# A change to a kernel

A Trainium2 kernel in raw Bass for eight cores. Each change is traced through the code before it is run; then its result is given, and at the end why.

## The inputs

The reference program's inputs, by name, type and shape, before any split over the cores:

~~~text
L0_attn_x: float32 [1, 2048, 256]
L0_attn_w_qkv: float32 [256, 768]
L0_attn_w_o: float32 [256, 256]
L0_ffn_ln_w: float32 [256]
L0_ffn_ff_ln_w: float32 [256]
L0_ffn_wq: float32 [256, 2048]
L0_ffn_wk: float32 [256, 512]
L0_ffn_wv: float32 [256, 512]
L0_ffn_wo: float32 [2048, 256]
L0_ffn_gate_w: float32 [256, 8]
L0_ffn_w1: float32 [8, 256, 896]
L0_ffn_w3: float32 [8, 256, 896]
L0_ffn_w2: float32 [8, 896, 256]
~~~

## The kernel

This version passes the check below. Parts that the changes do not touch are left out, as marked.

~~~python
from contextlib import ExitStack
import concourse.bass as bass
import numpy as np
from concourse import mybir
F32 = mybir.dt.float32
F32R = mybir.dt.float32r
BF16 = mybir.dt.bfloat16
ALU = mybir.AluOpType
ACT = mybir.ActivationFunctionType
AX = mybir.AxisListType
NCORES = 8
P = 128
T = 2048
D = 256
DK = D // P
NT = T // P
CH = 512
NC = T // CH
TPC = CH // P
EPS = 1e-5
NEG = -1e38
OWN = T // NCORES
OWN_B = P // NCORES
OT = OWN // P
# ... lines 25 to 27 left out
HB, KVB, HDB = 16, 4, 128
SCALE_B = 1.0 / float(np.sqrt(HDB))
REP = HB // KVB
QROWS = P // REP
NJ = OWN // QROWS
SPAN = T // NJ
NE, TOPK, FF = 8, 2, 896
# ... lines 35 to 37 left out
def wait(eng, sem, value):
    if value > 0:
        eng.wait_ge(sem, value)
class Chain:
    def __init__(self, eng, sem):
        self.eng, self.sem, self.n = eng, sem, 0
    def link(self, ins):
        ins.then_inc(self.sem, 1)
        self.n += 1
        self.eng.wait_ge(self.sem, self.n)
# ... lines 48 to 50 left out
    def sem(self, name):
        return self.stack.enter_context(self.nc.semaphore(name))
    def keep(self, name, shape, dt=F32):
        return self.stack.enter_context(self.nc.sbuf_tensor(name, shape, dt))
def memory(nc, stack):
    def sb(name, shape, dt=F32):
        return stack.enter_context(nc.sbuf_tensor(name, shape, dt))
    def ps(name, shape):
# ... lines 59 to 68 left out
        last = nc.vector.bn_stats(core.stats[:, t, :], src(t))
    chain.link(last)
    for t in range(tiles):
        last = nc.vector.bn_aggr(core.mv[:, t, :], core.stats[:, t, :])
# ... lines 73 to 88 left out
GROUPS = [(i, g) for i in range(NC) for g in range(NG)]
# ... lines 90 to 97 left out
NSB = 3
# ... lines 99 to 106 left out
RING_STEPS = ("piece", "maxima", "outputs", "rows", "rotate", "project")
# ... lines 108 to 120 left out
class AttentionOrder:
# ... lines 122 to 129 left out
        self.now, self.mode, self.half = 0.0, "F", [0.0, 0.0]
        self.dve = self.act = 0.0
        self.freed = [0.0] * NRB
        self.use = 0
        self.exped, self.valued, self.copied, self.bounded, self.loaded = [], [], {}, {}, {}
# ... lines 135 to 143 left out
    def start(self, ready, mode, half=0):
# ... lines 145 to 147 left out
    def run(self, start, work, mode, half=0):
# ... lines 149 to 159 left out
    def bank(self):
        return self.freed[self.use % NRB]
    def step(self):
# ... lines 163 to 191 left out
        def urgency(one):
            start, what, engine = one
# ... lines 194 to 199 left out
        start, what, _ = min(near, key=lambda one: (urgency(one), one[0]))
# ... lines 201 to 209 left out
    def do_side(self, start):
        bundle = self.side.pop(0)
        self.side_at += self.gap
        for step in bundle:
            self.steps.append(step)
            if step[0] == "rows":
                end = self.run(self.start(self.bank(), "F"), 0.44, "F")
# ... lines 217 to 219 left out
            elif step[0] == "rotate":
                end = self.run(self.start(self.bank(), "F"), 1.36, "F")
                self.dve = max(self.dve, end + self.LANDS) + 1.25
                self.take(self.dve + self.FREES)
            elif step[0] == "project":
                end = self.run(self.start(self.bank(), "F"), 1.37, "F")
# ... lines 226 to 237 left out
    def do_piece(self, start):
# ... lines 239 to 244 left out
        end = self.run(start, max(w, 2 * P) / 2400 + 0.017, "R", hh)
# ... lines 246 to 252 left out
    def do_maxima(self, start):
        n = min(n for n in self.bounded if n not in self.loaded)
        self.steps.append(("maxima", n))
        end = self.run(start, 0.12, "F")
# ... lines 257 to 259 left out
    def turn(self, start=None):
        n = self.turning.pop(0)
        self.steps.append(("outputs", n))
        end = self.run(self.start(max(self.bank(), self.copied[n]), "F"), 0.44, "F")
        self.dve = max(self.dve, end + self.LANDS) + 0.75
        self.take(self.dve + self.FREES)
    def do_score(self, start):
# ... lines 267 to 270 left out
        end = self.run(start, (CH - min(j * P, 2 * P)) / 2400 + 0.017 + (0.15 if kt >= TPC * GROUPS[n][0] else 0.0), "R", h % 2)
# ... lines 272 to 280 left out
    def do_values(self, start):
# ... lines 282 to 285 left out
        end = self.run(start, 4 * (CH - j * P) / 2400 + 0.03, "C")
# ... lines 287 to 292 left out
def stage_attention_a(core, x_in, wa_in, cos_in, sin_in, ident_in, consts, masks, mask_q, x, V, O_all, qk_a):
# ... lines 294 to 296 left out
    at = {step: r for r, step in enumerate(s for s in steps if s[0] in RING_STEPS)}
    pick, mask_k = masks
    with ExitStack() as st:
        sb, psum = memory(nc, st)
# ... lines 301 to 324 left out
        shift = sb("fr_shift", [P, NT, 1])
        w = p[:].rearrange("p n h q -> p (n h q)")[:, 0:DK * W].rearrange("p (k n) -> p k n", k=DK)
        ring = psum("ring_aa", [P, NRB, CH])
        ps = psum("ps_aa", [P, NSB, CH])
        po = psum("po_aa", [P, CH])
        x_loaded = [core.sem(f"fr_x_loaded{c}") for c in range(NC)]
        ident_loaded, const_loaded, w_loaded = (core.sem(f"fr_{n}_loaded") for n in ("ident", "const", "w"))
        tab_loaded = core.sem("fr_tab_loaded")
        set_up, chained, rooted = core.sem("fr_set_up"), core.sem("fr_chained"), core.sem("fr_rooted")
        shifted, normed, hi_done = (core.sem(f"fr_{n}") for n in ("shifted", "normed", "hi_done"))
# ... lines 335 to 344 left out
        exped, valued, o_copied, inverted = (core.sem(f"aa_{n}") for n in ("exped", "valued", "o_copied", "inverted"))
# ... lines 346 to 367 left out
        with nc.Block() as block:
            @block.sync
            def _(sp):
# ... lines 371 to 430 left out
            def _(pool):
# ... lines 432 to 448 left out
                def add(c, kind):
                    m = spread(c, kind)
                    for half in range(2):
                        wait_freed(pool, ("rotate", c, kind, half))
                    wait(pool, r_high, m)
                    wait(pool, r_low, m)
                    nc.gpsimd.tensor_tensor(r[:, 0, :], turn[:, 0, :], turn[:, 1, :], ALU.subtract).then_inc(summed, 1)
                    nc.gpsimd.tensor_tensor(r[:, 1, :], turn[:, 2, :], turn[:, 3, :], ALU.add).then_inc(summed, 1)
# ... lines 457 to 465 left out
            def _(pe):
# ... lines 467 to 492 left out
                def project(c, b):
                    bank = take(("project", c, b))
                    for tt in range(2):
                        s = slice((2 * b + tt) * P, (2 * b + tt + 1) * P)
                        for dk in range(DK):
                            last = three_products(nc, bank[:, tt * D:(tt + 1) * D], hT_hi[:, dk, s], hT_lo[:, dk, s],
                                                  w_hi[:, dk, 2 * D:W], w_lo[:, dk, 2 * D:W], dk == 0, dk == DK - 1)
                    last.then_inc(filled(("project", c, b)), 1)
# ... lines 501 to 516 left out
                def outputs(n):
# ... lines 518 to 539 left out
                def values(u):
                    n, i, g, kt, _, c0 = unit_of(u)
# ... lines 542 to 561 left out
            def _(act):
                def root(c0, c1):
                    act.wait_ge(chained, 2 if c0 == 0 else 6)
                    nc.scalar.activation(rstd[:, c0 * TPC:c1 * TPC, :], mv[:, c0 * TPC:c1 * TPC, 1:2], ACT.Sqrt,
                                         bias=core.eps[:]).then_inc(rooted, 1)
                def norm(c):
                    if c:
                        return
                    act.wait_ge(shifted, 1)
# ... lines 571 to 575 left out
                def rows(c, dk):
                    wait_filled(act, ("rows", c, dk))
                    if c:
                        wait_filled(act, ("project", c - 1, 1))
# ... lines 580 to 585 left out
                def project(c, b):
                    wait_filled(act, ("project", c, b))
                    t0 = c * TPC + 2 * b
                    nc.scalar.activation(V[:, t0:t0 + 2, :, 0:HDA],
                                         bank_of(("project", c, b)).rearrange("p (t h d) -> p t h d", t=2, h=HA),
                                         ACT.Copy).then_inc(free(("project", c, b)), 1)
                def score(u, h):
                    n, i, g, kt, _, c0 = unit_of(u)
# ... lines 594 to 597 left out
                    nc.scalar.activation(p[:, u % NPU, h, c0:CH], ps[:, b % NSB, c0:CH], ACT.Exp, scale=SCALE_A).then_inc(exped, 1)
                def copy(n):
                    act.wait_ge(valued, FIRST_UNIT[n + 1])
                    if n:
                        wait_filled(act, ("outputs", n - 1))
# ... lines 603 to 609 left out
            def _(dve):
                chain = Chain(dve, chained)
                def spreads(c0, c1):
# ... lines 613 to 625 left out
                    dve.sem_inc(shifted, c1 - c0)
                    if c0 == 0:
                        dve.wait_ge(w_high, 1)
                        nc.vector.tensor_tensor(w_lo[:], w, w_hi[:], ALU.subtract).then_inc(w_low, 1)
                def rows(c, dk):
                    step = ("rows", c, dk)
                    dve.wait_ge(hi_done, c * DK + dk + 1)
                    nc.vector.tensor_tensor(hT_lo[:, dk, :], bank_of(step), hT_hi[:, dk, :], ALU.subtract).then_inc(free(step), 1)
                def rotate(c, kind, half):
# ... lines 635 to 640 left out
                    nc.vector.tensor_tensor(turn[:, 3 if half == 0 else 1, :], bank, sin[:], ALU.mult).then_inc(free(step), 1)
# ... lines 642 to 644 left out
                def piece(n, st, t, c, hh):
# ... lines 646 to 648 left out
                    top = mx[:, n % 2, (hh * 2 + st) * TPC + t, c:c + 1]
                    w = piece_width(i, t, c)
                    if c < i:
                        nc.vector.tensor_reduce(top, bank_of(step)[:, 0:w], axis=AX.X, op=ALU.max).then_inc(free(step), 1)
# ... lines 653 to 655 left out
                    nc.vector.tensor_tensor_reduce(masked[:, at[step] % NRB, 0:w], bank_of(step)[:, 0:w], mask_q[:, CH - w:CH], 1.0, NEG, ALU.add, ALU.max,
                                                   top).then_inc(free(step), 1)
# ... lines 658 to 665 left out
                def maxima(n):
# ... lines 667 to 672 left out
                    nc.vector.tensor_tensor(nmT_lo[:, n % 2, :], bank, nmT_hi[:, n % 2, :], ALU.subtract).then_inc(free(step), 1)
                def outputs(n):
# ... lines 675 to 677 left out
                    if n:
                        wait_freed(dve, ("outputs", n - 1))
                    bank = bank_of(step).rearrange("p (t h v) -> p t h v", t=TPC, v=VW)
                    nc.vector.reciprocal(orec[:], bank[:, :, :, HDA:VA]).then_inc(inverted, 1)
                    dve.wait_ge(inverted, n + 1)
                    dst = O_all[:, i * TPC:(i + 1) * TPC, g * GH * HDA:(g + 1) * GH * HDA].rearrange("p t (h d) -> p t h d", h=GH)
                    nc.vector.tensor_tensor(dst, bank[:, :, :, 0:HDA], orec[:].broadcast_to([P, TPC, GH, HDA]),
                                            ALU.mult).then_inc(free(step), 1)
                nc.vector.memset(core.eps[:], EPS).then_inc(set_up, 1)
# ... lines 687 to 692 left out
class OutputRows:
# ... lines 694 to 696 left out
    def __init__(self, core, O_all, x_in, wo_in):
        self.core, self.nc, self.O_all, self.x_in, self.wo_in = core, core.nc, O_all, x_in, wo_in
        rows = core.spare[:, 0:4 * TPC * D].rearrange("p (n t d) -> p n t d", n=4, t=TPC)
        self.x, self.R, self.xn = rows[:, 0:2, :, :], rows[:, 2, :, :], rows[:, 3, :, :]
        self.shift = core.shift
# ... lines 702 to 704 left out
        self.hi, self.lo, self.y_done = (core.sem(f"or_{n}") for n in ("hi", "lo", "y_done"))
# ... lines 706 to 719 left out
        for dk in range(DK):
# ... lines 721 to 723 left out
    def project(self, pe, c, py, tiles=range(TPC)):
        pe.wait_ge(self.lo, (c + 1) * DK)
        if c:
            pe.wait_ge(self.chained, (c - 1) * self.LINKS + self.ADDED_AT)
        pe.wait_ge(self.wo_low, 1)
        for t in tiles:
            s = slice(t * P, (t + 1) * P)
            for dk in range(DK):
                last = three_products(self.nc, py[:, t // 2, (t % 2) * D:(t % 2 + 1) * D], self.oT_hi[:, dk, s], self.oT_lo[:, dk, s],
                                      self.wo_hi[:, dk, :], self.wo_lo[:, dk, :], dk == 0, dk == DK - 1)
        if TPC - 1 in tiles:
            last.then_inc(self.y_done, 1)
# ... lines 736 to 738 left out
    def high_part(self, act, c, tr):
        act.wait_ge(self.turned, c + 1)
        wait(act, self.y_done, c)
        for dk in range(DK):
            self.nc.scalar.activation(self.oT_hi[:, dk, :], tr[:, dk, :], ACT.Copy).then_inc(self.hi, 1)
    def root(self, act, c, k):
        core = self.core
# ... lines 746 to 749 left out
        self.nc.scalar.activation(core.rstd[:], src, ACT.Sqrt, bias=core.eps[:]).then_inc(self.rooted, 1)
    def low_weights(self, dve):
        dve.wait_ge(self.wo_high, 1)
        self.nc.vector.tensor_tensor(self.wo_lo[:], self.wo, self.wo_hi[:], ALU.subtract).then_inc(self.wo_low, 1)
    def low_part(self, dve, c, tr):
        for dk in range(DK):
            dve.wait_ge(self.hi, c * DK + dk + 1)
            self.nc.vector.tensor_tensor(self.oT_lo[:, dk, :], tr[:, dk, :], self.oT_hi[:, dk, :], ALU.subtract).then_inc(self.lo, 1)
    def first_steps(self, dve, py):
        self.chain = Chain(dve, self.chained)
        self.steps = self.norms(dve, self.chain, 0, py)
        return self.steps
    def norms(self, dve, chain, c, py):
        nc, core, shift, R = self.nc, self.core, self.shift, self.R
# ... lines 764 to 768 left out
        dve.wait_ge(self.y_done, c + 1)
# ... lines 770 to 794 left out
def rotate_unit(nc, eng, name, u, bufs, sems, tables, dst):
    bank_of, sw, tc, ts = bufs
    bank = bank_of(u)
# ... lines 798 to 805 left out
    elif name == "sin":
        eng.wait_ge(swapped, u + 1)
        wait(eng, rotated, u - 1)
        nc.gpsimd.tensor_tensor(ts[:, u % 2, :], sw[:, u % 2, :], sin, ALU.mult).then_inc(sin_done, 1)
    elif name == "cos":
        eng.wait_ge(swapped, u + 1)
        wait(eng, rotated, u - 1)
        nc.vector.tensor_tensor(tc[:, u % 2, :], bank, cos, ALU.mult).then_inc(cos_done, 1)
    elif name == "sum":
# ... lines 815 to 819 left out
        eng.tensor_tensor(dst, *parts, ALU.add).then_inc(rotated, 1)
def stage_middle(core, out_rows, wkv_in, cos_in, sin_in, cos_q_in, sin_q_in, K, V, Q, hq, for_queries):
# ... lines 822 to 824 left out
    with ExitStack() as st:
        sb, psum = memory(nc, st)
        x, R, xn = out_rows.x, out_rows.R, out_rows.xn
# ... lines 828 to 838 left out
        py = psum("md_py", [P, 2, CH])
# ... lines 840 to 845 left out
        h_turned, h_hi, h_lo, hq_done = (core.sem(f"md_{n}") for n in ("h_turned", "h_hi", "h_lo", "hq_done"))
# ... lines 847 to 854 left out
        last = (NC - 2) % 2
# ... lines 856 to 866 left out
        def low_weights(eng, half):
            eng.wait_ge(w_high, 1)
            eng.tensor_tensor(by_bank(w_lo[:])[:, half::2, :], w[:, half::2, :], by_bank(w_hi[:])[:, half::2, :],
                              ALU.subtract).then_inc(w_low, 1)
        with nc.Block() as block:
            @block.sync
            def _(sp):
# ... lines 874 to 882 left out
                for c in range(NC):
# ... lines 884 to 895 left out
                    if 2 <= c + 1 < NC:
                        sp.wait_ge(rotated, c * KVB)
                        load_tables(c + 1)
                sp.wait_ge(rotated, (NC - 1) * KVB)
# ... lines 900 to 903 left out
            def _(pe):
                def turn_o(c):
                    wait(pe, h_lo, (c - 1) * DK)
                    out_rows.turn(pe, c, tr)
                def turn_h(c):
                    pe.wait_ge(normed, c + 1)
                    pe.wait_ge(out_rows.lo, min(c + 2, NC) * DK)
                    wait(pe, h_lo, c * DK)
# ... lines 912 to 952 left out
                for c in range(NC):
                    pe.wait_ge(h_lo, (c + 1) * DK)
# ... lines 955 to 968 left out
            def _(act):
                def high_h(c):
                    act.wait_ge(h_turned, c + 1)
                    wait(act, v_done, (c - 1) * TPC)
                    for dk in range(DK):
                        nc.scalar.activation(hT_hi[:, c % 2, dk, :], tr[:, dk, :], ACT.Copy,
                                             scale=core.wcol[:, 0, dk:dk + 1]).then_inc(h_hi, 1)
                def own(c):
                    act.wait_ge(h_lo, (c + 1) * DK)
# ... lines 978 to 988 left out
                def high_queries(i):
                    tile, _, loaded = for_queries[i]
                    act.wait_ge(loaded, 16)
                    act.wait_ge(out_rows.y_done, NC)
# ... lines 993 to 1036 left out
            def _(pool):
                def shift_x(c):
                    pool.wait_ge(chained, c * LINKS + ADDED_AT)
                    wait(pool, own_stored, c * 2 * TPC * 16)
                    nc.gpsimd.tensor_tensor(x_out[:], x[:, c % 2, :, :], out_rows.shift[:].broadcast_to([P, TPC, D]), ALU.add).then_inc(x_done, 1)
                pool.wait_ge(chained, SCALE_AT)
                nc.gpsimd.tensor_tensor(xn, R, core.rstd[:].broadcast_to([P, TPC, D]), ALU.mult).then_inc(normed, 1)
# ... lines 1044 to 1057 left out
            def _(dve):
                def low_queries(i):
                    dve.wait_ge(w_q_high, i + 1)
                    nc.vector.tensor_tensor(q_parts[i][1], for_queries[i][0], q_parts[i][0], ALU.subtract).then_inc(w_q_low, 1)
                def low_h(c):
                    for dk in range(DK):
                        dve.wait_ge(h_hi, c * DK + dk + 1)
                        nc.vector.scalar_tensor_tensor(hT_lo[:, c % 2, dk, :], tr[:, dk, :], core.wcol[:, 0, dk:dk + 1],
                                                       hT_hi[:, c % 2, dk, :], ALU.mult, ALU.subtract).then_inc(h_lo, 1)
# ... lines 1067 to 1070 left out
                for _ in range(4):
# ... lines 1072 to 1077 left out
                for c in range(NC):
                    cosine = lambda g: rotate_unit(nc, dve, "cos", c * KVB + g, bufs, rot, tables(c), None)
# ... lines 1080 to 1107 left out
def query_weights(core, wq_in, room):
    PIECES_Q = KVB
    PW = HB * HDB // PIECES_Q
    tiles = [room[:, i * DK * PW:(i + 1) * DK * PW].rearrange("p (k n) -> p k n", k=DK) for i in range(PIECES_Q)]
    return [(tile, wq_in[:, :, i * PW:(i + 1) * PW], core.sem(f"q_w_loaded{i}")) for i, tile in enumerate(tiles)]
def attention_b_plan():
# ... lines 1114 to 1119 stand in the diff
    return order, pieces
def stage_attention_b(core, K, V, Q, wob_in, gate_in, tri_in, w_first):
    nc = core.nc
    order, pieces = attention_b_plan()
    UNITS, NP = len(order), len(pieces)
    first = [min(k for k, piece in enumerate(pieces) if piece[0] == n) for n in range(UNITS)]
    end = first[1:] + [NP]
    BANKS, AHEAD, NPB, NPT, NU = 5, 2, 4, 4, 4
# ... lines 1128 to 1140 stand in the diff
        pT = sb("b_pT", [P, NPT, CH])
        mx = sb("b_mx", [P, NU, CH // P])
        bias = sb("b_bias", [P, NU])
        rsum = sb("b_rsum", [P, NU, CH // P])
        rrec = sb("b_rrec", [P, NU])
        o = sb("b_o", [P, 2, NJ, HDB])
# ... lines 1147 to 1151 left out
        ps = psum("b_ps", [P, BANKS, CH])
# ... lines 1153 to 1156 left out
        scored, piece_maxed, maxed, biased, exped = (core.sem(f"b_{n}") for n in ("scored", "piece_maxed", "maxed", "biased", "exped"))
        turned, copied, valued = core.sem("b_turned"), [core.sem(f"b_copied{i}") for i in range(2)], core.sem("b_valued")
        summed, inverted, o_out, o_turned, o_hi, o_lo = (core.sem(f"b_{n}") for n in ("summed", "inverted", "o_out", "o_turned", "o_hi", "o_lo"))
        y_done, y_out = core.sem("b_y_done"), core.sem("b_y_out")
        def width(k):
            return pieces[k][2] * P
        def ends_unit(k):
            return k + 1 in end
        def bank(use):
            return pt[:, turn_at[use] % 2, :]
        def parts(tile, u):
            return tile[:, :, u * P:(u + 1) * P].rearrange("p h (j r) -> p h j r", r=QROWS)
        def turned_view(g, u):
            return bank(("outputs", g, u)).rearrange("p (j h r) -> p h j r", h=REP, r=QROWS)
        with nc.Block() as block:
            @block.sync
            def _(sp):
# ... lines 1174 to 1177 left out
                for dst, src in ((core.gate, gate_in), (core.tri, tri_in)):
                    sp.dma_start(dst[:], src).then_inc(core.router_loaded, 16)
                sp.dma_start(core.spare[:].rearrange("p (f w) -> p f w", f=FT), w_first).then_inc(core.expert_loaded, 16)
                for g in range(2, KVB):
# ... lines 1182 to 1184 left out
            def _(pe):
                def scores(k):
                    n, k0, size = pieces[k]
                    g, j = order[n]
                    wait(pe, exped, k - BANKS + 1)
                    out = ps[:, k % BANKS, 0:width(k)]
# ... lines 1191 to 1196 left out
                def bank_free(use):
                    if turn_at[use] >= 2:
                        what, n, u = turns[turn_at[use] - 2]
# ... lines 1200 to 1208 stand in the diff
                    bank_free(use)
                    for i in range(pieces[k][2]):
                        last = nc.tensor.transpose(bank(use)[:, i * P:(i + 1) * P], p[:, k % NPB, i * P:(i + 1) * P], core.ident[:])
                    last.then_inc(turned, 1)
                def values(k):
# ... lines 1214 to 1216 left out
                    if k0 == 0:
                        wait(pe, o_out, n)
                    for i in range(size):
                        last = nc.tensor.matmul(po[:], pT[:, k % NPT, i * P:(i + 1) * P], V[:, k0 + i, g * HDB:(g + 1) * HDB],
                                                start=k0 + i == 0, stop=ends_unit(k) and i == size - 1, skip_group_check=True)
                    last.then_inc(valued, 1)
# ... lines 1223 to 1238 stand in the diff
                                                  wo_hi[:, g * REP + h, :], wo_lo[:, g * REP + h, :], h == 0, h == REP - 1)
                    last.then_inc(y_done, 1)
                for k in range(BANKS):
                    scores(k)
                for k in range(SLOTS_B):
                    if k < NP:
                        turn(k)
                    if k + BANKS < NP:
                        scores(k + BANKS)
                    if 0 <= k - 1 < NP:
                        values(k - 1)
                    for what, g, u in extras.get(k, ()):
# ... lines 1251 to 1257 stand in the diff
                    n = pieces[k][0]
                    i = k - first[n]
                    act.wait_ge(biased, n + 1)
                    wait(act, turned, k - NPB + 1)
                    wait(act, inverted, n - NU + 1)
                    nc.scalar.activation(p[:, k % NPB, 0:width(k)], ps[:, k % BANKS, 0:width(k)], ACT.Exp, bias=bias[:, n % NU:n % NU + 1],
                                         scale=SCALE_B, accum_out=rsum[:, n % NU, i:i + 1]).then_inc(exped, 1)
# ... lines 1265 to 1267 left out
                    nc.scalar.activation(pT[:, k % NPT, 0:width(k)], bank(("piece", k, 0))[:, 0:width(k)], ACT.Copy).then_inc(copied[k % 2], 1)
                def high_weights(g):
                    act.wait_ge(w_loaded[g % 2], 16 * (g // 2 + 1))
# ... lines 1271 to 1277 stand in the diff
                    exp(k)
                for k in range(SLOTS_B):
                    if k < NP and k % 2 == 0:
# ... lines 1281 to 1286 stand in the diff
                        if what == "outputs":
                            outputs(g, u)
            @block.gpsimd
            def _(pool):
                for g in range(KVB):
                    s = slice(g * REP, (g + 1) * REP)
                    pool.wait_ge(w_high, g + 1)
                    nc.gpsimd.tensor_tensor(wo_lo[:, s, :], wo[:, g % 2, :, :], wo_hi[:, s, :], ALU.subtract).then_inc(w_low, 1)
            @block.vector
            def _(dve):
                def maximum(k):
                    n, _, size = pieces[k]
                    u, i = n % NU, k - first[n]
                    dve.wait_ge(scored, k + 1)
                    nc.vector.tensor_reduce(mx[:, u, i:i + 1], ps[:, k % BANKS, 0:width(k)], axis=AX.X, op=ALU.max).then_inc(piece_maxed, 1)
                    if ends_unit(k):
                        dve.wait_ge(piece_maxed, k + 1)
                        nc.vector.tensor_reduce(bias[:, u:u + 1], mx[:, u, 0:i + 1], axis=AX.X, op=ALU.max, negate=True).then_inc(maxed, 1)
                        dve.wait_ge(maxed, n + 1)
                        if n >= NU:
                            dve.wait_ge(exped, end[n - NU])
                        nc.vector.tensor_scalar(bias[:, u:u + 1], bias[:, u:u + 1], SCALE_B, None, ALU.mult).then_inc(biased, 1)
# ... lines 1309 to 1312 left out
                def output(n):
                    g, j = order[n]
                    u = n % NU
                    dve.wait_ge(exped, end[n])
                    nc.vector.tensor_reduce(rrec[:, u:u + 1], rsum[:, u, 0:end[n] - first[n]], axis=AX.X, op=ALU.add).then_inc(summed, 1)
                    dve.wait_ge(summed, n + 1)
                    nc.vector.reciprocal(rrec[:, u:u + 1], rrec[:, u:u + 1]).then_inc(inverted, 1)
                    dve.wait_ge(inverted, n + 1)
                    dve.wait_ge(valued, end[n])
# ... lines 1322 to 1333 stand in the diff
                for k in range(SLOTS_B + 1):
                    if 0 <= k - 2 < NP and ends_unit(k - 2):
                        output(pieces[k - 2][0])
                    if k < NP and k % 2 == 1:
                        copy(k)
                    if k + BANKS < NP:
                        maximum(k + BANKS)
                    for what, g, u in extras.get(k, ()):
                        if what == "outputs":
# ... lines 1343 to 1349 stand in the diff
    STEPS = NE * FT
    with ExitStack() as st:
        sb, psum = memory(nc, st)
        xn = sb("e_xn", [P, OT, D])
        hT_hi = sb("e_hT_hi", [P, DK, OWN], F32R)
        hT_lo = sb("e_hT_lo", [P, DK, OWN], F32R)
# ... lines 1356 to 1362 stand in the diff
        s1, gu = (sb(f"e_{n}", [P, 2, OWN]) for n in ("s1", "gu"))
        g_hi = sb("e_g_hi", [P, GR, OWN], F32R)
        g_lo = sb("e_g_lo", [P, GR, OWN], F32R)
        ph = psum("e_ph", [P, 4, 2, OWN])
        py = psum("e_py", [P, 2, OT, CH])
        tr, pl = ph[:, 2, :, :], ph[:, 3, 0, 0:OT * NE]
# ... lines 1369 to 1375 stand in the diff
        ROUTE_LINKS = 11
        def loaded(n):
            return w[n // FT % LS][:, n % FT, :]
        def w13(w, half, dk):
            c0 = (half * DK + dk) * P
            return w[:, c0:c0 + P]
        def split_low(eng, n):
            eng.wait_ge(w_high, n + 1)
            eng.tensor_tensor(w_lo[:, n % HS, :], loaded(n), w_hi[:, n % HS, :], ALU.subtract).then_inc(w_low[n % 2], 1)
        with nc.Block() as block:
            @block.sync
            def _(sp):
                for e in range(1, NE):
# ... lines 1389 to 1391 left out
                sp.wait_ge(normed, 2)
                sp.dma_start(out, core.X[:]).then_inc(stored, 16)
# ... lines 1394 to 1414 stand in the diff
                    for half in range(2):
                        for dk in range(DK):
                            last = three_products(nc, ph[:, n % 4, half, :], w13(w_hi[:, n % HS, :], half, dk), w13(w_lo[:, n % HS, :], half, dk),
                                                  hT_hi[:, dk, :], hT_lo[:, dk, :], dk == 0, dk == DK - 1)
                    last.then_inc(mixed, 1)
                def multiply(n):
                    e, f = divmod(n, FT)
                    pe.wait_ge(g_low, n + 1)
                    if f == 0:
                        wait(pe, y_out, OT * (e - 1))
                    for t in range(OT):
                        s = slice(t * P, (t + 1) * P)
                        last = three_products(nc, py[:, e % 2, t, 0:D], g_hi[:, n % GR, s], g_lo[:, n % GR, s],
                                              w_hi[:, n % HS, W13:], w_lo[:, n % HS, W13:], f == 0, f == FT - 1)
# ... lines 1429 to 1434 stand in the diff
                    multiply(n)
            @block.scalar
            def _(act):
# ... lines 1438 to 1443 left out
                def silu(n):
                    act.wait_ge(mixed, n + 1)
                    wait(act, gated, n - 1)
                    nc.scalar.activation(s1[:, n % 2, :], ph[:, n % 4, 0, :], ACT.Silu).then_inc(silued, 1)
# ... lines 1448 to 1453 left out
                nc.scalar.activation(core.rstd[:, 0:OT, :], core.rstd[:, 0:OT, :], ACT.Sqrt, bias=core.eps[:]).then_inc(rooted, 1)
                split(1)
# ... lines 1456 to 1471 stand in the diff
                    if n + SA < STEPS:
                        split(n + SA)
                act.wait_ge(chained, RMS_LINKS + ROUTE_LINKS + LN_AT)
                nc.scalar.activation(core.rstd[:, 0:OT, :], core.mv[:, 0:OT, 1:2], ACT.Sqrt, bias=core.eps[:]).then_inc(rooted, 1)
            @block.gpsimd
            def _(pool):
                for n in range(1, STEPS, 2):
                    split_low(pool, n)
# ... lines 1480 to 1492 stand in the diff
                        nc.vector.tensor_tensor(gt[:, t, :, :], lj, le, ALU.is_gt)
                        last = nc.vector.tensor_tensor(eq[:, t, :, :], lj, le, ALU.is_equal)
                    chain.link(last)
                    for t in range(OT):
                        last = nc.vector.tensor_tensor(eq[:, t, :, :], eq[:, t, :, :], core.tri[:], ALU.mult)
                    chain.link(last)
# ... lines 1499 to 1509 stand in the diff
                    nc.vector.tensor_tensor(gu[:, n % 2, :], s1[:, n % 2, :], ph[:, n % 4, 1, :], ALU.mult).then_inc(gated, 1)
                def low_part(n):
                    dve.wait_ge(g_high, n + 1)
                    nc.vector.tensor_tensor(g_lo[:, n % GR, :], gu[:, n % 2, :], g_hi[:, n % GR, :], ALU.subtract).then_inc(g_low, 1)
                def output(e):
                    dve.wait_ge(multiplied, (e + 1) * FT)
                    wait(dve, y_out, OT * e)
                    for t in range(OT):
                        nc.vector.scalar_tensor_tensor(core.R[:, t, :], py[:, e % 2, t, 0:D], gates[:, t, e:e + 1], core.R[:, t, :],
                                                       ALU.mult, ALU.add).then_inc(y_out, 1)
                rms_norm_root(nc, chain, core, OT, lambda t: core.R[:, t, :], rooted, 1)
                for t in range(OT):
                    last = nc.vector.tensor_scalar(xn[:, t, :], core.R[:, t, :], core.rstd[:, t, :], None, ALU.mult)
                last.then_inc(normed, 1)
                split_low(dve, 0)
                dve.wait_ge(h_hi, DK)
# ... lines 1526 to 1534 stand in the diff
                        gate_tile(n + 1)
# ... lines 1536 to 1543 stand in the diff
                        output(e - 1)
                output(NE - 1)
                dve.wait_ge(y_out, OT * NE)
                layer_norm_root(nc, chain, core, OT, lambda t: core.R[:, t, :], rooted, 2)
                for t in range(OT):
                    last = nc.vector.tensor_scalar(xn[:, t, :], core.R[:, t, :], core.mv[:, t, 0:1], core.rstd[:, t, :], ALU.subtract, ALU.mult)
                chain.link(last)
                nc.vector.tensor_tensor(core.X[:], core.X[:], xn[:], ALU.add).then_inc(normed, 1)
def program(nc, x, ident, identb, pick, mask_q, mask_k, maskb, wcol, cos_a, sin_a, cos_b, sin_b, cos_q, sin_q, wa, woa, wkv, wq, wob,
            gate, tri, w_experts, out):
    with ExitStack() as root:
        core = Core(nc, root)
        qk_a = nc.dram_tensor("qk_a", [2, HA, 2, 2, FA, T], F32, kind="Internal").ap()
        core.X = core.keep("X_own", [P, OT, D])
        core.R = core.keep("R_own", [P, OT, D])
        core.ident = core.keep("ident", [P, P])
        core.identb = core.keep("identb", [P, P], BF16)
        masks = [core.keep(name, [P, 2, P], BF16) for name in ("pick", "mask_k")]
        mask_q_all = core.keep("mask_q", [P, CH], BF16)
        core.maskb = core.keep("maskb", [P, SPAN], BF16)
        core.wcol = core.keep("wcol", [P, 2, DK])
        core.eps = core.keep("eps", [P, 1])
        core.stats = core.keep("stats", [P, TPC, 6])
        core.mv = core.keep("mv", [P, TPC, 2])
        core.rstd = core.keep("rstd", [P, TPC, 1])
        core.shift = core.keep("shift", [P, TPC, 1])
        core.gate = core.keep("gate", [P, DK, NE])
        core.tri = core.keep("tri", [P, NE, NE])
        core.spare = core.keep("spare", [P, FT * WE])
        core.router_loaded, core.expert_loaded = core.sem("router_loaded"), core.sem("expert_loaded")
        consts = ((core.identb, identb), (masks[0], pick), (mask_q_all, mask_q), (masks[1], mask_k), (core.maskb, maskb), (core.wcol, wcol))
        with ExitStack() as st:
            sb, _ = memory(nc, st)
            O_then_Q = sb("O_then_Q", [P, NT * D])
            O_all = O_then_Q[:].rearrange("p (t d) -> p t d", t=NT)
            Q = O_then_Q[:].rearrange("p (g j h r) -> p g j h r", g=KVB, j=NJ, h=REP)
            out_rows = OutputRows(core, O_all, x, woa)
            V_a = core.spare[:, 0:NT * HA * VA].rearrange("p (t h d) -> p t h d", t=NT, h=HA)
            stage_attention_a(core, x, wa, cos_a, sin_a, ident, consts, masks, mask_q_all, O_all, V_a, O_all, qk_a)
            K = sb("K_b", [P, KVB, T])
            V = sb("V_b", [P, NT, KVB * HDB])
            with ExitStack() as st_q:
                sb_q, _ = memory(nc, st_q)
# ... lines 1587 to 1589 left out
            stage_attention_b(core, K, V, Q, wob, gate, tri, w_experts[0])
# ... lines 1591 to 1594 left out
def shape_constants(core):
# ... lines 1596 to 1606 left out
    twice = lambda tab: np.ascontiguousarray(np.repeat(tab[:, own][:, None, :], 2, axis=1))
# ... lines 1608 to 1612 left out
    at = np.arange(SPAN)
# ... lines 1614 to 1619 left out
    return dict(ident=np.eye(P, dtype=f), identb=np.eye(P, dtype=f).astype(bf), pick=by_half(np.eye(P)), mask_q=mask_q, mask_k=by_half(later.T), maskb=maskb,
                cos_a=np.tile(np.cos(ang_a).astype(f), (HA, 1)), sin_a=np.tile(np.sin(ang_a).astype(f), (HA, 1)),
                cos_b=cos_b, sin_b=sin_b, cos_q=twice(cos_b), sin_q=twice(sin_b), tri=np.ascontiguousarray(tri))
# ... lines 1623 to 1654 left out
~~~

## The check

Each version is built for the chip and then run in the instruction-level simulator with its race detector on. The run must end, and the outputs must be finite and agree with the reference within bounds. A version can fail by a data race, a semaphore race, a deadlock, NaN or inf, wrong values, a read of memory that it has not written, or a refusal by the build. The simulator fills memory that was never written with NaN and refuses most reads of bytes that still belong to an earlier tile. The race detector takes semaphore waits and drains, with what follows from them, as order. Queue order serves between TensorE's matmuls and transposes, except in the row-tile case below; on another engine it does not order a compute instruction's write after an earlier compute instruction's read, whatever the distance. It also counts as data races, when nothing orders them, two engines on one PSUM bank and 32-partition quadrant, reads included; two matmuls from different row tiles of one tiling mode into one bank and quadrant; and two Pool instructions in which different Q7 cores both read or both write the same 16 partitions, the cores being counted from each operand's start partition. A wait on an engine's compute instruction covers its earlier compute instructions. Most reads of SBUF or PSUM bytes last written under another tensor's name are refused, padding included.

## Change 1, to the kernel above

~~~diff
--- before.py
+++ after.py
@@ -1114,6 +1114,9 @@
     order = []
     for g in range(KVB):
         js = [j for a, b in zip(range(NJ // 2), range(NJ - 1, NJ // 2 - 1, -1)) for j in (a, b)]
+        if g == KVB - 1:
+            late, soon = range(NJ - 1, NJ // 2 - 1, -1), range(NJ // 2 - 1, -1, -1)
+            js = [j for some in (late, soon) for j in some][::-1]
         order += [(g, j) for j in (js if g % 2 == 0 else js[::-1])]
     tiles = lambda j: (j + 1) * SPAN // P
     pieces = [(n, k0, min(CH // P, tiles(j) - k0)) for n, (g, j) in enumerate(order) for k0 in range(0, tiles(j), CH // P)]
@@ -1128,13 +1131,21 @@
     extras = {}
     for g in range(KVB):
         last = end[(g + 1) * NJ - 1] - 1
-        for at, what in ((last + 2, ("outputs", g, 0)), (last + 3, ("outputs", g, 1)), (last + 5, ("project", g, 0))):
+        half = end[g * NJ + NJ // 2 - 1] - 1
+        if g < KVB - 1:
+            plan = ((last + 2, ("outputs", g, 0)), (last + 3, ("outputs", g, 1)), (last + 5, ("project", g, 2)))
+        else:
+            plan = ((half + 2, ("outputs", g, 1)), (half + 4, ("project", g, 1)), (last + 2, ("outputs", g, 0)), (last + 3, ("project", g, 0)))
+        for at, what in plan:
             extras.setdefault(at, []).append(what)
     SLOTS_B = NP + 5
     turns = []
     for k in range(SLOTS_B):
         turns += [("piece", k, 0)] * (k < NP) + extras.get(k, [])
     turn_at = {use: i for i, use in enumerate(turns)}
+    out_steps = [use for use in turns if use[0] == "outputs"]
+    y_steps = [use for use in turns if use[0] == "project"]
+    rows_of = lambda which: range(OT) if which == 2 else (which,)
     with ExitStack() as st:
         sb, psum = memory(nc, st)
         p = sb("b_p", [P, NPB, CH])
@@ -1200,9 +1211,9 @@
                         if what == "piece":
                             pe.wait_ge(copied[n % 2], n // 2 + 1)
                         elif what == "outputs":
-                            pe.wait_ge(o_lo, OT * n + u + 1)
+                            pe.wait_ge(o_lo, out_steps.index((what, n, u)) + 1)
                         else:
-                            pe.wait_ge(y_out, n + 1)
+                            pe.wait_ge(y_out, y_steps.index((what, n, u)) + 1)
                 def turn(k):
                     use = ("piece", k, 0)
                     pe.wait_ge(exped, k + 1)
@@ -1223,16 +1234,16 @@
                 def outputs(g, u):
                     use = ("outputs", g, u)
                     bank_free(use)
-                    pe.wait_ge(o_out, (g + 1) * NJ)
+                    pe.wait_ge(o_out, g * NJ + NJ // 2 if (g, u) == (KVB - 1, 1) else (g + 1) * NJ)
                     for i in range(NJ // OT):
                         last = nc.tensor.transpose(bank(use)[:, i * P:(i + 1) * P], o[:, g % 2, u * NJ // OT + i, :], core.ident[:])
                     last.then_inc(o_turned, 1)
-                def project(g):
-                    use = ("project", g, 0)
+                def project(g, which):
+                    use = ("project", g, which)
                     bank_free(use)
-                    pe.wait_ge(o_lo, OT * (g + 1))
+                    pe.wait_ge(o_lo, max(out_steps.index(("outputs", g, u)) for u in rows_of(which)) + 1)
                     pe.wait_ge(w_low, g + 1)
-                    for u in range(OT):
+                    for u in rows_of(which):
                         for h in range(REP):
                             s = slice(u * P, (u + 1) * P)
                             last = three_products(nc, bank(use)[:, u * D:(u + 1) * D], oT_hi[:, h, s], oT_lo[:, h, s],
@@ -1251,7 +1262,9 @@
                         if what == "outputs":
                             outputs(g, u)
                         else:
-                            project(g)
+                            project(g, u)
+                for _ in range(12):
+                    nc.tensor.transpose(ps[:, 0, 0:P], core.ident[:], core.ident[:])
             @block.scalar
             def _(act):
                 def exp(k):
@@ -1271,7 +1284,7 @@
                     s = slice(g * REP, (g + 1) * REP)
                     nc.scalar.activation(wo_hi[:, s, :], wo[:, g % 2, :, :], ACT.Copy).then_inc(w_high, 1)
                 def outputs(g, u):
-                    act.wait_ge(o_turned, OT * g + u + 1)
+                    act.wait_ge(o_turned, out_steps.index(("outputs", g, u)) + 1)
                     wait(act, y_done, g)
                     nc.scalar.activation(parts(oT_hi, u), turned_view(g, u), ACT.Copy).then_inc(o_hi, 1)
                 for k in range(AHEAD):
@@ -1281,6 +1294,8 @@
                         copy(k)
                     if k + AHEAD < NP:
                         exp(k + AHEAD)
+                    if k + AHEAD == NP:
+                        nc.scalar.activation(core.shift[:, 0, :], core.eps[:], ACT.Sqrt)
                     if k % BANKS == 0 and 1 <= k // BANKS <= KVB:
                         high_weights(k // BANKS - 1)
                     for what, g, u in extras.get(k, ()):
@@ -1322,12 +1337,15 @@
                     wait(dve, o_turned, OT * (g - 1))
                     nc.vector.tensor_scalar(o[:, g % 2, j, :], po[:], rrec[:, u:u + 1], None, ALU.mult).then_inc(o_out, 1)
                 def outputs(g, u):
-                    dve.wait_ge(o_hi, OT * g + u + 1)
+                    dve.wait_ge(o_hi, out_steps.index(("outputs", g, u)) + 1)
                     nc.vector.tensor_tensor(parts(oT_lo, u), turned_view(g, u), parts(oT_hi, u), ALU.subtract).then_inc(o_lo, 1)
-                def add(g):
-                    dve.wait_ge(y_done, g + 1)
-                    wait(dve, y_out, g)
-                    nc.vector.tensor_tensor(core.R[:], core.R[:], bank(("project", g, 0)).rearrange("p (u d) -> p u d", u=OT),
+                def add(g, which):
+                    at = y_steps.index(("project", g, which))
+                    dve.wait_ge(y_done, at + 1)
+                    wait(dve, y_out, at)
+                    s = slice(0, OT) if which == 2 else slice(which, which + 1)
+                    nc.vector.tensor_tensor(core.R[:, s, :], core.R[:, s, :],
+                                            bank(("project", g, which)).rearrange("p (u d) -> p u d", u=OT)[:, s, :],
                                             ALU.add).then_inc(y_out, 1)
                 for k in range(BANKS):
                     maximum(k)
@@ -1343,7 +1361,7 @@
                             outputs(g, u)
                     for what, g, u in extras.get(k - 1, ()):
                         if what == "project":
-                            add(g)
+                            add(g, u)
 def stage_experts(core, w_in, out):
     nc = core.nc
     GR, HS, SA, LS = 4, 7, 5, 3
@@ -1356,7 +1374,7 @@
         hf = sb("e_hf", [P, DK, OWN])
         logits, gates, rank, ex = (sb(f"e_{n}", [P, OT, NE]) for n in ("logits", "gates", "rank", "ex"))
         gt, eq = (sb(f"e_{n}", [P, OT, NE, NE]) for n in ("gt", "eq"))
-        top, tot = (sb(f"e_{n}", [P, OT, 1]) for n in ("top", "tot"))
+        top = sb("e_top", [P, OT, 1])
         w = [core.spare[:].rearrange("p (f w) -> p f w", f=FT)] + [sb(f"e_w{i}", [P, FT, WE])[:] for i in range(1, LS)]
         w_hi = sb("e_w_hi", [P, HS, WE], F32R)
         w_lo = sb("e_w_lo", [P, HS, WE], F32R)
@@ -1369,7 +1387,7 @@
         w_loaded = [core.expert_loaded] + [core.sem(f"e_w_loaded{i}") for i in range(1, LS)]
         chained, rooted, normed, turned = (core.sem(f"e_{n}") for n in ("chained", "rooted", "normed", "turned"))
         h_hi, h_lo, hf_done, routed = (core.sem(f"e_{n}") for n in ("h_hi", "h_lo", "hf_done", "routed"))
-        shifted, exped = core.sem("e_shifted"), core.sem("e_exped")
+        compared, exped = core.sem("e_compared"), core.sem("e_exped")
         w_high, w_low = core.sem("e_w_high"), [core.sem(f"e_w_low{i}") for i in range(2)]
         mixed, silued, gated, g_high, g_low = (core.sem(f"e_{n}") for n in ("mixed", "silued", "gated", "g_high", "g_low"))
         multiplied, y_out, stored = core.sem("e_multiplied"), core.sem("e_y_out"), core.sem("e_stored")
@@ -1394,21 +1412,29 @@
                 sp.wait_ge(stored, 16)
             @block.tensor
             def _(pe):
+                def hold(count):
+                    for _ in range(count):
+                        nc.tensor.transpose(ph[:, 0, 0, 0:P], core.ident[:], core.ident[:])
+                hold(24)
                 pe.wait_ge(normed, 1)
                 for dk in range(DK):
                     for t in range(OT):
                         last = nc.tensor.transpose(tr[:, dk, t * P:(t + 1) * P], xn[:, t, dk * P:(dk + 1) * P], core.ident[:])
                 last.then_inc(turned, 1)
-                pe.wait_ge(core.router_loaded, 32)
-                pe.wait_ge(hf_done, DK)
-                for t in range(OT):
-                    for dk in range(DK):
-                        last = nc.tensor.matmul(pl[:, t * NE:(t + 1) * NE], hf[:, dk, t * P:(t + 1) * P], core.gate[:, dk, :],
-                                                start=dk == 0, stop=dk == DK - 1)
-                last.then_inc(routed, 1)
+                hold(12)
                 pe.wait_ge(h_lo, DK)
+                def router():
+                    pe.wait_ge(core.router_loaded, 32)
+                    pe.wait_ge(hf_done, DK)
+                    for t in range(OT):
+                        for dk in range(DK):
+                            last = nc.tensor.matmul(pl[:, t * NE:(t + 1) * NE], hf[:, dk, t * P:(t + 1) * P], core.gate[:, dk, :],
+                                                    start=dk == 0, stop=dk == DK - 1)
+                    last.then_inc(routed, 1)
                 def mix(n):
                     pe.wait_ge(w_low[n % 2], n // 2 + 1)
+                    if n == 2:
+                        pe.wait_ge(hf_done, DK)
                     if n == 3:
                         pe.wait_ge(chained, RMS_LINKS + 1)
                     wait(pe, gated, n - 3)
@@ -1429,6 +1455,7 @@
                     last.then_inc(multiplied, 1)
                 mix(0)
                 mix(1)
+                router()
                 for n in range(STEPS):
                     if n + 2 < STEPS:
                         mix(n + 2)
@@ -1456,16 +1483,16 @@
                 act.wait_ge(turned, 1)
                 for dk in range(DK):
                     nc.scalar.activation(hT_hi[:, dk, :], tr[:, dk, :], ACT.Copy, scale=core.wcol[:, 1, dk:dk + 1]).then_inc(h_hi, 1)
-                act.wait_ge(h_lo, DK)
                 for dk in range(DK):
                     nc.scalar.activation(hf[:, dk, :], tr[:, dk, :], ACT.Copy, scale=core.wcol[:, 1, dk:dk + 1]).then_inc(hf_done, 1)
                 split(2)
-                act.wait_ge(shifted, 1)
-                nc.scalar.activation(ex[:], gates[:], ACT.Exp).then_inc(exped, 1)
                 silu(0)
                 for n in range(3, SA):
                     split(n)
                 for n in range(STEPS):
+                    if n == SA:
+                        act.wait_ge(compared, 1)
+                        nc.scalar.activation(ex[:], gates[:], ACT.Tanh, scale=0.5).then_inc(exped, 1)
                     if n + 1 < STEPS:
                         silu(n + 1)
                     high_part(n)
@@ -1480,13 +1507,10 @@
             @block.vector
             def _(dve):
                 chain = Chain(dve, chained)
-                def shift_logits():
-                    dve.wait_ge(core.router_loaded, 32)
+                def keep_logits():
                     dve.wait_ge(routed, 1)
                     chain.link(nc.vector.tensor_copy(logits[:], pl.rearrange("p (t e) -> p t e", e=NE)))
-                    chain.link(nc.vector.tensor_reduce(top[:], logits[:], axis=AX.X, op=ALU.max))
-                    nc.vector.tensor_tensor(gates[:], logits[:], top[:].broadcast_to([P, OT, NE]), ALU.subtract).then_inc(shifted, 1)
-                def route():
+                def rank_experts():
                     for t in range(OT):
                         lj = logits[:, t:t + 1, :].broadcast_to([P, NE, NE])
                         le = logits[:, t, :].rearrange("p (e a) -> p e a", a=1).broadcast_to([P, NE, NE])
@@ -1499,11 +1523,14 @@
                     chain.link(nc.vector.tensor_tensor(gt[:], gt[:], eq[:], ALU.add))
                     chain.link(nc.vector.tensor_reduce(rank[:], gt[:], axis=AX.X, op=ALU.add))
                     chain.link(nc.vector.tensor_scalar(rank[:], rank[:], float(TOPK) - 0.5, None, ALU.is_lt))
+                    chain.link(nc.vector.tensor_tensor(gates[:], logits[:], rank[:], ALU.mult))
+                    chain.link(nc.vector.tensor_reduce(top[:], gates[:], axis=AX.X, op=ALU.add))
+                    chain.link(nc.vector.tensor_scalar(logits[:], logits[:], 2.0, None, ALU.mult))
+                    nc.vector.tensor_tensor(gates[:], logits[:], top[:].broadcast_to([P, OT, NE]), ALU.subtract).then_inc(compared, 1)
+                def share():
                     dve.wait_ge(exped, 1)
-                    chain.link(nc.vector.tensor_tensor(ex[:], ex[:], rank[:], ALU.mult))
-                    chain.link(nc.vector.tensor_reduce(tot[:], ex[:], axis=AX.X, op=ALU.add))
-                    chain.link(nc.vector.reciprocal(tot[:], tot[:]))
-                    chain.link(nc.vector.tensor_tensor(gates[:], ex[:], tot[:].broadcast_to([P, OT, NE]), ALU.mult))
+                    chain.link(nc.vector.tensor_scalar(ex[:], ex[:], 0.5, 0.5, ALU.mult, ALU.add))
+                    chain.link(nc.vector.tensor_tensor(gates[:], ex[:], rank[:], ALU.mult))
                 def gate_tile(n):
                     dve.wait_ge(silued, n + 1)
                     wait(dve, g_low, n - 1)
@@ -1526,9 +1553,9 @@
                 for dk in range(DK):
                     nc.vector.scalar_tensor_tensor(hT_lo[:, dk, :], tr[:, dk, :], core.wcol[:, 1, dk:dk + 1], hT_hi[:, dk, :],
                                                    ALU.mult, ALU.subtract).then_inc(h_lo, 1)
-                shift_logits()
                 for n in range(2, SA, 2):
                     split_low(dve, n)
+                keep_logits()
                 gate_tile(0)
                 for n in range(STEPS):
                     if n + 1 < STEPS:
@@ -1536,8 +1563,10 @@
                     low_part(n)
                     if n + SA < STEPS and (n + SA) % 2 == 0:
                         split_low(dve, n + SA)
+                    if n == SA - 2:
+                        rank_experts()
                     if n == SA:
-                        route()
+                        share()
                         assert chain.n == RMS_LINKS + ROUTE_LINKS, chain.n
                     e, f = divmod(n, FT)
                     if e and f == 1:
~~~

### Trace

1. The hunks, in order.
 - `attention_b_plan`: for g = 3 the unit order changes.
 - `extras`: the project key becomes 2 (both rows), or 0/1 for g = 3. `out_steps`, `y_steps` and `rows_of` are new.
 - `bank_free`, PE `outputs`, PE `project`: waits on `o_lo`, `y_out`, `o_out` become list positions.
 - PE tail of stage b: 12 transposes into `ps[:, 0, 0:P]`.
 - ACT `outputs`: `o_turned` index. A dummy Sqrt writes `core.shift[:, 0, :]`.
 - DVE `outputs`, `add`: indices, and row slices of `core.R`.
 - Experts: `tot` is removed, `shifted` becomes `compared`.
 - PE: `hold` transposes into `ph[:, 0, 0, 0:P]`, and `router()` moves behind mix(1). mix(2) gains a wait on `hf_done`.
 - ACT: `act.wait_ge(h_lo, DK)` is removed before the `hf` copies. Exp becomes Tanh at n = SA.
 - DVE: the routing is split into `keep_logits`, `rank_experts`, `share`.

2. Order of g = 3. QROWS = 128/4 = 32, NJ = 8, SPAN = 256, OT = 2. `js` is reversed twice, giving j = 7,6,5,4,3,2,1,0. Tiles are 2(j+1), so pieces per unit are 4,4,3,3,2,2,1,1. Each g has 20 pieces and NP = 80. Units 24 to 31 end at 64, 68, 71, 74, 76, 78, 79, 80. Hence half = 73, last = 79, and the extras fall at 75, 77, 81, 82, within SLOTS_B = 85.

3. Does the uneven order break the reuse of `bias[:, u]`? `maximum` writes it by `tensor_reduce` before its own `exped` wait, so that wait does not give the order, but `scored` can. `scores(k)` waits for `exped >= k - 4`. Unit 31 ends at k = 79, which gives exped >= 75, and end[27] = 74. Unit 30 gives 74 against end[26] = 71. The margin is one piece, and it holds.

4. Do the banks of `pt` deadlock near the end? Turn positions: piece 75 at 84, outputs(3,1) 85, piece 76 86, piece 77 87, project(3,1) 88, pieces 78 and 79 at 89 and 90, outputs(3,0) 91, project(3,0) 92.
 - outputs(3,1) waits `o_out >= 28`. DVE output(27) runs at slot 75 and needs valued 74, from PE slot 74. Units 24 to 27 are j = 7 to 4, exactly the `o` rows 4 to 7 that u = 1 reads.
 - Piece 77 waits o_lo >= 7, given by DVE at slot 75. project(3,1) waits for piece 76's copy, made by ACT at slot 76.
 - Piece 79 waits y_out >= 4; add(3,1) runs at DVE slot 78, after project at PE slot 77.
 - values(79) waits o_out >= 31; output(30) runs at DVE slot 80 with valued 79.
 - project(3,0) waits o_lo >= 8, from DVE slot 81. Its add is at slot 83.
 No cycle appears.

5. Does outputs(3,0) overwrite `oT_hi` that project(3,1) reads? ACT's `y_done` wait is only for 3, but `parts(oT_hi, 0)` is columns 0 to 127 and project(3,1) reads 128 to 255. They are disjoint. `add` touches `core.R[:, which]` in turn, with `wait(dve, y_out, at)`.

6. The 12 tail transposes write `ps` bank 0, last read for piece 75. turn(75) waited exped >= 76, and that exp waited for `biased` of unit 28, which follows both DVE reads through `piece_maxed`. That closes. The Sqrt reads `core.eps` and writes one [P,1] column of `core.shift`, both legal for ScalarE.

7. `hold(24)` comes before the `normed` wait. Does it meet stage b's readers? The printed opening of the DVE block reads `core.R` with no wait on `y_out`, so the stages already rest on the end of the block. The block's own code is not printed, so nothing more is claimed. Within the stage, bank 0 of `ph` (each `ph[:, i]` is 2·256·4 = 2048 bytes, one bank) has no other user until mix(0), itself on TensorE.

8. The DVE wait on `router_loaded` has gone, although `core.tri` is still read. PE waits `router_loaded` 32 before the matmul that increments `routed`, and `keep_logits` waits `routed`. The order carries over.

9. Chain count: keep 1, comparing through is_lt 5, then 3, then `share` 2. The total is 11 = ROUTE_LINKS. mix(3) overwrites `pl` in bank 3 after `chained >= RMS_LINKS + 1`, which is the logits copy. It closes.

10. Gate arithmetic: `top` is the sum of the two kept logits, so 2l − top is l minus the other one. 0.5·tanh(d/2) + 0.5 is the two-way softmax, and `rank` masks the rest. ACT waits `compared` at n = 5, and DVE gives it at n = 3. `share` at DVE n = 5 waits for the Tanh issued before silu(6). No cycle.

11. The removed ACT wait. `tr` is `ph[:, 2, :, :]`, both dk halves in one bank, all 128 partitions. ACT writes `hT_hi` from `tr` with `.then_inc(h_hi, 1)`, then goes straight on to `activation(hf[:, dk, :], tr[:, dk, :], ...)`. DVE does `dve.wait_ge(h_hi, DK)` and runs `scalar_tensor_tensor(hT_lo[:, dk, :], tr[:, dk, :], ...)`. Does anything order these two pairs of reads?
 - ACT to DVE: the DVE wait is on `h_hi`, which reaches 2 before the first `hf` copy. DVE does not wait `hf_done` before these reads.
 - DVE to ACT: `act.wait_ge(h_lo, DK)` was that order, and it is deleted. Between the two ACT loops no wait remains.
 - PE waits for `h_lo` and for `hf_done`, but only after both, so that orders mix(2) and not the readers.
 So ACT and DVE read bank 2 in all four quadrants with no order. The Trainium skill's PSUM page says ScalarE and VectorE reads of one bank and quadrant collide, read against read included, and return wrong data.

12. Could another failure come earlier? The new operands are legal: TensorE transposes in fp32 go to PSUM, and each DVE instruction has one PSUM input at most. `tot` is dropped, so space does not grow. No build refusal shows, and the attention stage before this closes.

13. Weighing: the one fault is step 11, present on every schedule, since both readers are released by the same `h_hi` increments and nothing separates them. The tight margin of step 3 and the unit order close. The forecast is a race report on the PSUM bank of `tr`, between the ACT `hf` copies and the DVE low part.

Verdict before the run: it fails with a data race (chance of passing: 3 in 100).

### Result

The version failed with a data race.

~~~text
PsumBankConflict: PSUM bank conflict (core 0): DVE READ(e_ph) and the earlier Activation READ(e_ph) both use PSUM bank 2, partitions 0-31, and nothing orders them: the earlier instruction is Activation instruction #945 and engine DVE is only synchronized with Activation instructions through #943.
Prior Instruction I-13252 : ACT Activation out=[dt.float32@e_hf_set+256:[[512, 128], [1, 256]]] in=[dt.float32@e_ph_set+1280:[[2048, 128], [1, 256]], 0, dt.float32@wcol_set+3:[[4, 128], [1, 1]], 0] func=ActivationFunctionType.Copy  update:S[e_hf_done]++1
Current Instruction I-13775 : DVE TensorScalarPtr wait:S[e_h_hi]>=2 out=[dt.float32r@e_hT_lo_set:[[512, 128], [1, 256]]] in=[dt.float32@e_ph_set+1024:[[2048, 128], [1, 256]], dt.float32@wcol_set+2:[[4, 128], [1, 1]], dt.float32r@e_hT_hi_set:[[512, 128], [1, 256]]] op0=AluOpType.mult reverse0=False op1=AluOpType.subtract reverse1=False apply_transpose=False is_tensor_scalar_addr=False is_scalar_tensor_tensor=True is_tensor_tensor_scan=False negate_second_output=False  update:S[e_h_lo]++1
~~~

## Trying a fix

Step 11 found this fault: Activation #945 is the second `hf` copy, reading `e_ph` bank 2, and DVE, released by `h_hi` >= 2, knows only #943, the last `hT_hi` copy. The repair restores `act.wait_ge(h_lo, DK)` before the `hf` copies, ordering DVE's reads first.

~~~diff
--- before.py
+++ after.py
@@ -1484,4 +1484,5 @@
                 for dk in range(DK):
                     nc.scalar.activation(hT_hi[:, dk, :], tr[:, dk, :], ACT.Copy, scale=core.wcol[:, 1, dk:dk + 1]).then_inc(h_hi, 1)
+                act.wait_ge(h_lo, DK)
                 for dk in range(DK):
                     nc.scalar.activation(hf[:, dk, :], tr[:, dk, :], ACT.Copy, scale=core.wcol[:, 1, dk:dk + 1]).then_inc(hf_done, 1)
~~~

Both DVE reads of `tr` now complete before either `hf` copy starts, so bank 2 has one reader at a time. The wait closes no cycle: DVE needs only `h_hi` and the earlier `split_low(dve, 0)` to reach `h_lo` 2. `router()` and mix(2) still wait for `hf_done`, and the chain stays at 11 links. What remains is a fault later in the experts stage, such as the new routing, that the first report hid. That is unlikely. Chance of passing: 91 in 100.

The patched version passed the check.

The pass confirms the race and its cure: both VectorE reads of `tr` now come before either `hf` copy. The other hunks passed only together, and the patched version was not run on a chip. The patch gives up the overlap of the `hf` copies with the low part and keeps the rest of the change. `dve.wait_ge(hf_done, DK)` before the low part would also order the pair, by making VectorE wait instead.

## Why change 1 failed

The deciding rule comes from the Trainium skill's PSUM page and the message: two engines on one bank and quadrant conflict, reads included. Before the change, `act.wait_ge(h_lo, DK)` protected these lines by holding the `hf` copies until VectorE had finished with `tr`.

A chip would be exposed too: the page measured ScalarE-read with VectorE-read raising `PSUM_COLLISION`, with colliding readers mostly getting wrong data. This kernel on a chip: not run.

The trace in hindsight. The forecast was right, by the real cause: step 11 found the deleted wait, the bank and the engine pair. Recounted, 80 pieces, unit ends 64 to 80, the extras at 75, 77, 81 and 82, the turn positions 84 to 92 and the 11 links all stand. One clause of step 13 is false: the `h_hi` increments release only VectorE, while the `hf` copies wait for nothing after `act.wait_ge(turned, 1)` and follow the `hT_hi` copies in ACT's own order. Step 1 also lists the `o_out` wait among the list positions; in the diff it is a count of units computed from `g`, `NJ` and `KVB`. The forecast does not change.

Step 7 left stage b's hand-over to the unseen block code. The 11 links of step 9 all stand in the printed lines or the diff; `RMS_LINKS`, on which its `chained` wait also rests, is set in left-out lines. The pass of the patched version shows, for the simulator and for the hunks together, that the order of g = 3, the `hold` transposes, the tail transposes and the Tanh gates meet the check; the trace named no second fault.

To carry over. When a change deletes a wait on an engine that accesses a PSUM bank, list every other engine's accesses to the same bank and quadrant, reads included, and find the wait, or the chain of waits, that still orders each pair.
